# Attention block followed by a routed mixture-of-experts feed-forward layer

A Trainium2 kernel in raw Bass, and a series of changes to it. Each change is traced through the code, then its result is given.

A first block normalises `x`, transposes it through PSUM, computes router logits and builds the expert tables on the vector engine, then runs attention in `NS` = 8 passes, while GpSimd scatters token rows into `xg_rows` by expert slot. A second block runs the experts over `NF` = 70 tiles of 128 rows: `NG` = 38 routed tiles sorted by expert, then `NT` = 32 tiles for the shared expert. Per tile the tensor engine issues `up`, `h_turn` and `down`, with `down(g - 1)` placed after `up(g)`, and the vector engine reads each `down` out of `bank[6]`. GpSimd stages and splits each expert's weights into one of two sets, `e % 2`; `w_split` tells the tensor engine how many experts are ready, and `y_ps`, compared with an entry of `end_tab`, tells GpSimd when a set may be rewritten. Inside a block, ordering between engines comes from explicit semaphores.

## The inputs

The reference program's inputs, by name, type and shape:

~~~text
L0_attn_x: float32 [1, 4096, 256]
L0_attn_wq: float32 [256, 256]
L0_attn_wk: float32 [256, 256]
L0_attn_wv: float32 [256, 256]
L0_attn_wgq: float32 [256, 128]
L0_attn_wgk: float32 [256, 128]
L0_attn_wgv: float32 [256, 128]
L0_attn_r_out_w: float32 [128, 256]
L0_attn_gate_local_w: float32 [16, 16]
L0_attn_gate_remote_w: float32 [16, 16]
L0_attn_w_out: float32 [256, 256]
L0_ffn_Wr: float32 [8, 256]
L0_ffn_W1: float32 [8, 1024, 256]
L0_ffn_W2: float32 [8, 256, 1024]
L0_ffn_W3: float32 [8, 1024, 256]
~~~

## The kernel

This version passes the check below. Parts that the changes do not touch are left out, as marked.

~~~python
from contextlib import ExitStack
import concourse.bass as bass
from concourse import mybir
ALU = mybir.AluOpType
ACT = mybir.ActivationFunctionType
AX = mybir.AxisListType
F32 = mybir.dt.float32
F32R = mybir.dt.float32r
BF16 = mybir.dt.bfloat16
I32 = mybir.dt.int32
P = 128
D = 256
KD = D // P
S = 4096
NT = S // P
SUP = 4
NS = NT // SUP
SW = SUP * P
H, HD = 16, 16
VW = HD + 1
GH = 8
NL = 64
W = 64
KW = W + P
E = 8
R = E - 1
FF = 1024
FT = FF // P
NG = (S + R * (P - 1)) // P
NF = NG + NT
NEG = -1.0e30
EPS = 1e-5
def moe_block(nc, x, wq, wk, wv, wgq, wgk, wgv, r_out, gate_l, gate_r, w_out, wr_t, w1_t, w3_t, w2_t, out):
    xn_rows = nc.dram_tensor("xn_rows", (S, D), F32, kind="Internal").ap()
    xg_rows = nc.dram_tensor("xg_rows", (NG * P, D), F32, kind="Internal").ap()
    yg_rows = nc.dram_tensor("yg_rows", (NG * P, D), F32, kind="Internal").ap()
    with ExitStack() as ctx:
        def sb(name, shape, dt=F32, c=ctx):
            return c.enter_context(nc.sbuf_tensor(name, shape, dt))
        def sem(name):
            return ctx.enter_context(nc.semaphore(name))
        bank = [ctx.enter_context(nc.psum_tensor(f"bank{i}", [P, 512], F32)) for i in range(8)]
# ... lines 43 to 49 left out
        par_tab = sb("par_tab", [1, NF + 2], I32)
        end_tab = sb("end_tab", [1, 8], I32)
        names = """consts x_in w_in x_norm_d x_norm_t xn_out xt_ps xt_dve xt_act lg_ps lg_sb rstd_a rstd_d
            wprep pool_zero pooled zero_out rt_exp rt_oh rt_pre rt_done gk_ps gk_done gmats
            x_split proj_ps proj_a proj_d s_ps s_sub p_exp pt_ps pt_a pt_d pv o_a cmb1 xr_ps xr_a rem_ps
            cmb2 yt_ps yt_a o_ps o_d mx_done
            tl_in sc_out stage st_done w_split xin xt2_ps xh2 xl2 u_ps silu h_sb ht_ps hh hl y_ps y_sb y_out gath fin gt out_done""".split()
        m = {n: sem("q_" + n) for n in names}
        x_in = [sem(f"q_x_in{j}") for j in range(2)]
# ... lines 59 to 65 left out
        class Chain:
            def __init__(self, eng, s):
                self.eng, self.s, self.n, self.base, self.per, self.it = eng, s, 0, 0, 0, None
            def link(self, ins):
                self.n += 1
                ins.then_inc(self.s, 1)
                v = self.base + self.n
                self.eng.wait_ge(self.s, v if self.it is None else self.it * self.per + v)
            def loop(self, it, per):
                self.it, self.per, self.base, self.n = it, per, self.base + self.n, 0
            def done(self, times):
                assert self.n == self.per, self.n
                self.base, self.n, self.it = self.base + times * self.per, 0, None
        att = ExitStack()
        with att:
            def sa(name, shape, dt=F32):
                return sb(name, shape, dt, att)
# ... lines 83 to 92 left out
            NW = 2 * D + D + P + D
            QC, KC, GC, VC = 0, 2 * D, 3 * D, 3 * D + P
# ... lines 95 to 109 left out
            XW = W + SW + W
# ... lines 111 to 145 left out
            ntl = sa("ntl", [P, R])
            st_e = sa("st_e", [P, R + 1])
            ge = sa("ge", [1, R - 1, NF + 2])
            rtf = sa("rtf", [1, 2, NF + 2])
            slotf = sa("slotf", [P, NT])
            tl = [sa(f"tl{j}", [P, D]) for j in range(4)]
            LAG = 2
            UN = 5
            NU = SUP * UN
            STEPS = NU + 7
            def unit(n):
                return n // UN, (0, -1, 1, 2, 3)[n % UN]
            def tail(n):
                q = n - (UN - 1) - LAG - 1
                return (q // UN, q % UN) if q >= 0 and q // UN < SUP and q % UN < 4 else None
            xr = x.rearrange("(t p) d -> p t d", p=P)
            blk = nc.Block()
            with blk as block:
                @block.sync
                def _(sp):
# ... lines 166 to 179 left out
                    sp.dma_start(xg_rows.rearrange("(g p) d -> p g d", p=P),
                                 zrow[:].rearrange("p (o d) -> p o d", o=1).broadcast_to([P, NG, D])).then_inc(m["zero_out"], 16)
                    with sp.Fori(0, NS // 2) as i:
                        for j in range(2):
# ... lines 184 to 193 left out
                def _(g):
                    ch = Chain(g, pch)
                    G = nc.gpsimd
# ... lines 197 to 232 left out
                    ch.link(G.iota(gidx[:], pattern=[[1, NF + 2]], base=0, channel_multiplier=0, allow_small_or_imprecise_dtypes=True))
                    ch.link(G.tensor_scalar(last[:], gidx[:], float(NG), None, ALU.is_ge))
                    G.memset(wh[:, :, 0:2 * D].bitcast(F32), 0.0)
                    G.memset(wl[:, :, 0:2 * D].bitcast(F32), 0.0).then_inc(m["consts"], 1)
# ... lines 237 to 248 left out
                    G.memset(gw[:], 0.0).then_inc(m["wprep"], 1)
                    g.wait_ge(m["xt_dve"], NS)
                    with g.Fori(0, NS) as s:
                        G.tensor_copy(xh[:], xnt[:, :, bass.ds(s * SW, XW)]).then_inc(m["x_split"], 1)
                        g.wait_ge(m["x_split"], s * 2 + 1)
                        G.tensor_tensor(tick[:, 2:3], zrow[:, 0:1], zrow[:, 0:1], ALU.add)
                        G.tensor_tensor(xl[:], xnt[:, :, bass.ds(s * SW, XW)], xh[:].bitcast(F32), ALU.subtract).then_inc(m["x_split"], 1)
                        g.wait_ge(m["proj_ps"], s * 13 + 13)
                        G.tensor_tensor(tick[:, 1:2], zrow[:, 0:1], zrow[:, 0:1], ALU.add)
                    g.wait_ge(m["rt_done"], 1)
                    g.wait_ge(m["zero_out"], 16)
                    for t in range(NT):
                        g.wait_ge(tl_in[t % 4], 16 * (t // 4 + 1))
                        G.indirect_dma_start(xg_rows, bass.IndirectOffsetOnAxis(slot[:, t:t + 1], 0), tl[t % 4][:], None).then_inc(sc_out[t % 4], 16)
                    for j in range(4):
                        g.wait_ge(sc_out[j], 16 * (NT // 4))
                @block.tensor
                def _(pe):
                    T = nc.tensor
                    pe.wait_ge(m["consts"], 1)
                    with pe.Fori(0, NS // 2) as i:
                        for j in range(2):
                            pe.wait_ge(m["x_norm_t"], i * 2 + (j + 1))
                            if j:
                                pe.wait_ge(m["xt_dve"], i * 2 + 1)
                            for k in range(KD):
                                for t in range(SUP):
                                    last_ = T.transpose(bank[k][:, P * t:P * t + P], xn_t[j][:, t, P * k:P * k + P], ident[:])
                            last_.then_inc(m["xt_ps"], 1)
                            pe.wait_ge(m["xt_act"], i * 2 + (j + 1))
                            pe.wait_ge(m["w_in"], 16 * 11)
                            if j:
                                pe.wait_ge(m["lg_sb"], i * 2 + 1)
                            for t in range(SUP):
                                for k in range(KD):
                                    last_ = T.matmul(bank[2][:, E * t:E * t + E], xts[j][:, k, P * t:P * t + P], wrt[:, k, :],
                                                     start=(k == 0), stop=(k == KD - 1))
                            last_.then_inc(m["lg_ps"], 1)
                        pe.wait_ge(m["xt_dve"], i * 2 + 2)
                        pe.wait_ge(m["lg_sb"], i * 2 + 2)
                    pe.wait_ge(m["rt_oh"], 1)
                    T.matmul(bank[3][:, 0:R * NT], u_tri[:], oh[:].rearrange("p e t -> p (e t)"), start=True, stop=True)
                    T.matmul(bank[3][:, 256:256 + R * NT], ones[:], oh[:].rearrange("p e t -> p (e t)"), start=True, stop=True).then_inc(m["rt_pre"], 1)
                    pe.wait_ge(m["pooled"], 1)
                    for k in range(KD):
                        T.matmul(bank[4][:, 0:NL], wraw[:, k, 3 * D + P:3 * D + 2 * P], pool_t[:, k, 0, :], start=(k == 0), stop=(k == KD - 1))
                    for k in range(KD):
                        last_ = T.matmul(bank[4][:, 256:256 + P], pool_t[:, k, :, :].rearrange("p a n -> p (a n)"),
                                         wraw[:, k, 3 * D + 2 * P:3 * D + 3 * P], start=(k == 0), stop=(k == KD - 1))
                    last_.then_inc(m["gk_ps"], 1)
                    pe.wait_ge(m["wprep"], 1)
                    pe.wait_ge(m["gk_done"], 1)
                    def three(dst, stat_h, stat_l, mov_h, mov_l, ks):
                        n = 0
                        for k in ks:
                            for a, b in ((stat_h, mov_h), (stat_h, mov_l), (stat_l, mov_h)):
                                last_ = T.matmul(dst, a(k), b(k), start=(n == 0), stop=(n == 3 * len(ks) - 1))
                                n += 1
                        return last_
                    with pe.Fori(0, NS) as s:
                        pe.wait_ge(m["x_split"], s * 2 + 2)
                        wcol = lambda c: ((lambda k: wh[:, k, c:c + P]), (lambda k: wl[:, k, c:c + P]))
                        pieces = []
                        for b in range(2):
                            for g2 in range(2):
                                pieces.append((QC + D * b + P * g2, W, SW))
                        pieces += [(KC, W, SW), (KC + P, W, SW)]
                        for n_, (c, x0, w_) in enumerate(pieces):
                            three(bank[n_][:, 0:w_], *wcol(c), lambda k: xh[:, k, x0:x0 + w_], lambda k: xl[:, k, x0:x0 + w_],
                                  range(KD)).then_inc(m["proj_ps"], 1)
                        for g2 in range(2):
                            last_ = three(bank[6][:, W * g2:W * g2 + W], *wcol(KC + P * g2), lambda k: xh[:, k, 0:W], lambda k: xl[:, k, 0:W], range(KD))
                        last_.then_inc(m["proj_ps"], 1)
                        three(bank[7][:], *wcol(GC), lambda k: xh[:, k, W:W + SW], lambda k: xl[:, k, W:W + SW], range(KD)).then_inc(m["proj_ps"], 1)
                        for c in range(SUP + 1):
                            if c % 2 == 0:
                                pe.wait_ge(m["proj_a"], s * 7 + (c // 2 + 1))
                            else:
                                pe.wait_ge(m["proj_d"], s * 6 + (c // 2 + 1))
                            three(bank[c][:, 0:D], lambda k: xh[:, k, P * c:P * c + P], lambda k: xl[:, k, P * c:P * c + P],
                                  lambda k: wh[:, k, VC:VC + D], lambda k: wl[:, k, VC:VC + D], range(KD)).then_inc(m["proj_ps"], 1)
                        pe.wait_ge(m["proj_a"], s * 7 + 7)
                        pe.wait_ge(m["proj_d"], s * 6 + 6)
                        for n in range(STEPS):
                            if n < NU:
                                i, u = unit(n)
                                if u < 0:
                                    if i >= 2:
                                        pe.wait_ge(m["o_d"], s * SUP + i - 1)
                                    elif i == 1:
                                        pe.wait_ge(m["s_sub"], s * NU + n - UN + 1)
# ... lines 340 to 395 left out
                            if tail(n):
# ... lines 397 to 409 left out
                                else:
# ... lines 411 to 413 left out
                                    last_.then_inc(m["o_ps"], 1)
                        pe.wait_ge(m["o_d"], s * SUP + SUP)
                @block.vector
                def _(v):
                    V = nc.vector
                    ch = Chain(v, dch)
                    v.wait_ge(m["consts"], 1)
                    with v.Fori(0, NS // 2) as i:
                        ch.loop(i, 2 * 2)
                        for j in range(2):
# ... lines 424 to 438 left out
                            for k in range(KD):
                                ins = V.tensor_copy(xnt[:, k, bass.ds(i * (2 * SW) + (W + SW * j), SW)], bank[k][:])
                            ins.then_inc(m["xt_dve"], 1)
                            v.wait_ge(m["lg_ps"], i * 2 + (j + 1))
                            V.tensor_copy(logit[:, bass.ds(i * (2 * SUP) + SUP * j, SUP), :],
                                          bank[2][:, 0:SUP * E].rearrange("p (t e) -> p t e", e=E)).then_inc(m["lg_sb"], 1)
                        for j in range(2):
                            v.wait_ge(xn_out[j], i * 16 + 16)
                        ch.done(NS // 2)
                    v.wait_ge(m["lg_sb"], NS)
                    bc = lambda a, n: a.rearrange("p (t o) -> p t o", o=1).broadcast_to([P, NT, n])
                    be = lambda a: a.rearrange("p (e o) -> p e o", o=1).broadcast_to([P, R, NT])
                    ch.link(V.tensor_reduce(lmx[:], logit[:], AX.X, ALU.max))
                    V.tensor_tensor(le[:], logit[:], bc(lmx[:], E), ALU.subtract).then_inc(m["rt_exp"], 1)
                    v.wait_ge(m["rt_exp"], 2)
                    ch.link(V.tensor_reduce(lsum[:], le[:], AX.X, ALU.add))
                    ch.link(V.reciprocal(lsum[:], lsum[:]))
                    ch.link(V.tensor_tensor(le[:], le[:], bc(lsum[:], E), ALU.mult))
# ... lines 457 to 460 left out
                    V.tensor_tensor(oh[:].rearrange("p e t -> p t e"), eq[:], bc(lmx[:], R), ALU.is_equal).then_inc(m["rt_oh"], 1)
                    ch.link(V.tensor_tensor(lsum[:], le[:, :, 0], p1[:], ALU.add))
                    ch.link(V.tensor_scalar(lsum[:], lsum[:], 1e-9, None, ALU.max))
                    ch.link(V.reciprocal(lsum[:], lsum[:]))
                    V.tensor_tensor(gate0[:], le[:, :, 0], lsum[:], ALU.mult)
# ... lines 466 to 471 left out
                    for sh in (1, 2, 4, 8, 16):
                        V.tensor_copy(cum[1 - a][:, :, 0:sh], cum[a][:, :, 0:sh])
                        ch.link(V.tensor_tensor(cum[1 - a][:, :, sh:], cum[a][:, :, sh:], cum[a][:, :, 0:NT - sh], ALU.add))
                        a = 1 - a
                    ch.link(V.tensor_tensor(cnt[:], cum[a][:, :, NT - 1:NT].broadcast_to([P, R, NT]),
                                            it128[:].rearrange("p (o t) -> p o t", o=1).broadcast_to([P, R, NT]), ALU.is_gt))
                    V.memset(st_e[:], 0.0)
                    ch.link(V.tensor_reduce(ntl[:], cnt[:], AX.X, ALU.add))
                    for e in range(R):
                        ch.link(V.tensor_tensor(st_e[:, e + 1:e + 2], st_e[:, e:e + 1], ntl[:, e:e + 1], ALU.add))
                    ch.link(V.tensor_tensor(cum[a][:], cum[a][:], tot, ALU.subtract))
                    ch.link(V.tensor_tensor(pre[:], pre[:], cum[a][:], ALU.add))
                    ch.link(V.scalar_tensor_tensor(out=pre[:], in0=be(st_e[:, 0:R]), scalar=float(P), in1=pre[:], op0=ALU.mult, op1=ALU.add))
                    ch.link(V.tensor_tensor(pre[:], pre[:], oh[:], ALU.mult))
                    ch.link(V.tensor_reduce(slotf[:], pre[:].rearrange("p e t -> p t e"), AX.X, ALU.add))
                    V.tensor_copy(slot[:], slotf[:])
                    ch.link(V.tensor_tensor(ge[:], gidx[:].rearrange("p (o g) -> p o g", o=1).broadcast_to([1, R - 1, NF + 2]),
                                            st_e[0:1, 1:R].rearrange("p (e o) -> p e o", o=1).broadcast_to([1, R - 1, NF + 2]), ALU.is_ge))
                    ch.link(V.tensor_reduce(rtf[:, 0, :], ge[:].rearrange("p e g -> p g e"), AX.X, ALU.add))
                    V.tensor_tensor(rtf[:, 0, :], rtf[:, 0, :], last[:], ALU.add)
                    ch.link(V.tensor_tensor(ge[:, 0:3, :], ge[:, 0:6:2, :], ge[:, 1:6:2, :], ALU.subtract))
                    ch.link(V.tensor_reduce(rtf[:, 1, :], ge[:, 0:3, :].rearrange("p e g -> p g e"), AX.X, ALU.add))
                    ch.link(V.tensor_tensor(rtf[:, 1, :], rtf[:, 1, :], last[:], ALU.add))
                    V.tensor_scalar(end_tab[0:1, 0:R], st_e[0:1, 1:R + 1], 1.0, None, ALU.add)
                    V.tensor_copy(rank_tab[:], rtf[:, 0, :])
                    V.tensor_copy(par_tab[:], rtf[:, 1, :]).then_inc(m["rt_done"], 1)
                    v.wait_ge(m["xt_dve"], NS)
                    for k in range(KD):
                        ins = V.tensor_reduce(pool_t[:, k, 0, :], xnt[:, k, W:W + S].rearrange("p (n c) -> p n c", n=NL), AX.X, ALU.add)
                    ch.link(ins)
                    ch.link(V.tensor_scalar(pool_t[:, :, 0, :], pool_t[:, :, 0, :], 1.0 / (S // NL), None, ALU.mult))
                    V.tensor_copy(pool_t[:, :, 1, :], pool_t[:, :, 0, :]).then_inc(m["pooled"], 1)
                    v.wait_ge(m["gk_ps"], 1)
                    V.tensor_tensor(gkbd[:], bank[4][:, 0:NL].rearrange("p (o n) -> p o n", o=1).broadcast_to([P, GH, NL]),
                                    hmask[:].rearrange("p (h o) -> p h o", o=1).broadcast_to([P, GH, NL]), ALU.mult)
                    pm = pmask[:].rearrange("p (a b o) -> p a b o", a=1, o=1)
                    gv4 = gvbd[:].rearrange("p (a b) v -> p a b v", b=2)
                    for b in range(2):
                        V.tensor_scalar(gv4[:, :, b, 0:HD], bank[4][:, 256:256 + P].rearrange("p (a b d) -> p a b d", b=2, d=HD)[:, :, b, :],
                                        pmask[:, b:b + 1], None, ALU.mult)
                    V.tensor_copy(gv4[:, :, :, HD:VW], pm.broadcast_to([P, 4, 2, 1])).then_inc(m["gk_done"], 1)
                    v.wait_ge(m["wprep"], 1)
                    v.wait_ge(m["w_in"], 16 * 11)
                    for g2 in range(2):
                        for j in range(2):
                            ins = V.tensor_scalar(gw[:, g2, H * j + GH * g2:H * j + GH * g2 + GH], hmask[:], gw_raw[:, g2, j:j + 1], None, ALU.mult)
                    ins.then_inc(m["gmats"], 1)
                    with v.Fori(0, NS) as s:
                        ch.loop(s, 5 * SUP)
                        def maxes(n):
                            return sum(1 if unit(k)[1] < 0 else 2 for k in range(n))
# ... lines 523 to 533 left out
                        for n in range(STEPS):
# ... lines 535 to 569 left out
                            if n - (UN - 1) - LAG >= 0 and (n - (UN - 1) - LAG) % UN == 0 and (n - (UN - 1) - LAG) // UN < SUP:
# ... lines 571 to 573 left out
                                r3 = osb[:, 272:408].rearrange("p (h v) -> p h v", v=VW)
                                V.tensor_scalar(gsg[:], gsg[:], 1.0, None, ALU.add)
                                V.reciprocal(rcp[:, 0:H], o3[:, :, HD])
                                ch.link(V.reciprocal(rcp[:, H:H + GH], r3[:, :, HD]))
# ... lines 578 to 581 left out
                            if tail(n):
                                i, stage = tail(n)
                                if stage == 1:
                                    v.wait_ge(m["rem_ps"], s * SUP + i + 1)
                                    ch.link(V.tensor_tensor(mix[:], bank[7][:, 0:D].rearrange("p (h d) -> p h d", d=HD),
                                                            gsg[:, 1, :].rearrange("p (h o) -> p h o", o=1).broadcast_to([P, H, HD]), ALU.mult))
                                    V.tensor_tensor(mix[:], mix[:], loc[:], ALU.add).then_inc(m["cmb2"], 1)
                                elif stage == 3:
                                    v.wait_ge(m["o_ps"], s * SUP + i + 1)
                                    at_ = acc[:, bass.ds(s * SUP + i, 1), :].rearrange("p o d -> p (o d)")
                                    V.tensor_tensor(at_, bank[7][:, 0:D], at_, ALU.add).then_inc(m["o_d"], 1)
                        ch.done(NS)
                @block.scalar
                def _(a):
                    A = nc.scalar
# ... lines 597 to 651 left out
        with ffn:
            def sf(name, shape, dt=F32):
                return sb(name, shape, dt, ffn)
# ... lines 655 to 672 left out
            with blk2 as block:
                @block.sync
                def _(sp):
                    def load(g, j, rows):
                        sp.dma_start(xin[j][:], rows).then_inc(xin_in[j], 16)
                    load(0, 0, xg_rows[0:P, :])
                    load(1, 1, xg_rows[P:2 * P, :])
                    with sp.Fori(0, NG // 2 - 1) as i:
                        for j in range(2):
                            sp.wait_ge(m["xt2_ps"], i * 2 + (j + 1))
                            load(None, j, xg_rows[bass.ds(i * (2 * P) + (2 + j) * P, P), :])
                            sp.wait_ge(m["y_sb"], i * 2 + (j + 1))
                            sp.dma_start(yg_rows[bass.ds(i * (2 * P) + j * P, P), :], ysb[j][:]).then_inc(y_out[j], 16)
                    for j in range(2):
                        sp.wait_ge(m["xt2_ps"], NG - 1 + j)
                        load(None, j, xn_rows[j * P:j * P + P, :])
                        sp.wait_ge(m["y_sb"], NG - 1 + j)
                        sp.dma_start(yg_rows[(NG - 2 + j) * P:(NG - 1 + j) * P, :], ysb[j][:]).then_inc(y_out[j], 16)
                    with sp.Fori(0, NT // 2 - 1) as i:
                        for j in range(2):
                            sp.wait_ge(m["xt2_ps"], i * 2 + (NG + j + 1))
                            load(None, j, xn_rows[bass.ds(i * (2 * P) + (2 + j) * P, P), :])
                            sp.wait_ge(m["y_sb"], i * 2 + (NG + j + 1))
                            sp.dma_start(out[bass.ds(i * (2 * P) + j * P, P), :], ysb[j][:]).then_inc(y_out[j], 16)
                    for j in range(2):
# ... lines 698 to 702 left out
                def _(a):
                    A = nc.scalar
# ... lines 705 to 707 left out
                    def x_hi(g):
                        a.wait_ge(m["xt2_ps"], g + 1)
                        A.copy(fxh[:].rearrange("p k t -> p (k t)"), bank[7][:, 0:D]).then_inc(m["xh2"], 1)
                    def body(g, nxt):
                        for q in range(2):
                            a.wait_ge(m["u_ps"], g * 2 + (q + 1))
                            A.activation(sl[:, q, :], bank[2 * q][:], ACT.Silu).then_inc(m["silu"], 1)
                        if nxt:
                            x_hi(g + 1)
                        a.wait_ge(m["ht_ps"], g + 1)
                        for q in range(2):
                            A.copy(hth[:, 512 * q:512 * q + 512], bank[4 + q][:]).then_inc(m["hh"], 1)
# ... lines 720 to 722 left out
                        for j in range(2):
                            body(i * 2 + (1 + j), True)
                    body(NF - 1, False)
                @block.gpsimd
                def _(g):
                    G = nc.gpsimd
                    w1v = w1_t.rearrange("e (k p) f -> e p k f", p=P)
                    w3v = w3_t.rearrange("e (k p) f -> e p k f", p=P)
                    w2v = w2_t.rearrange("e (k p) n -> e p k n", p=P)
                    stores = [0]
                    def stage(e):
                        G.dma_start(st13[:, :, 0, :], w1v[e]).then_inc(m["stage"], 16)
                        G.dma_start(st13[:, :, 1, :], w3v[e]).then_inc(m["stage"], 16)
                        G.dma_start(st2[:], w2v[e]).then_inc(m["stage"], 16)
                    G.memset(gtick0[:], 0.0).then_inc(m["gt"], 1)
                    g.wait_ge(m["gt"], 1)
                    stage(0)
                    for e in range(E):
                        b = e % 2
                        if e >= 2:
                            g.wait_ge(m["y_ps"], g.value_load(end_tab[0:1, e - 2:e - 1], min_val=1, max_val=NG + 1))
                            G.tensor_tensor(gtick[:], gtick0[:], gtick0[:], ALU.add)
                        g.wait_ge(m["stage"], 48 * (e + 1))
                        G.tensor_copy(w13h[:, b], st13[:]).then_inc(m["st_done"], 1)
                        G.tensor_copy(w2h[:, b], st2[:]).then_inc(m["st_done"], 1)
                        g.wait_ge(m["st_done"], 4 * e + 2)
                        G.tensor_tensor(w13l[:, b], st13[:], w13h[:, b].bitcast(F32), ALU.subtract).then_inc(m["st_done"], 1)
                        G.tensor_tensor(w2l[:, b], st2[:], w2h[:, b].bitcast(F32), ALU.subtract).then_inc(m["st_done"], 1)
                        g.wait_ge(m["st_done"], 4 * e + 4)
                        if e + 1 < E:
                            stage(e + 1)
                        G.memset(gat[0][0:1, 0:1], 0.0).then_inc(m["w_split"], 1)
                    for j in range(2):
                        g.wait_ge(y_out[j], 16 * (NG // 2))
                    g.wait_ge(m["w_split"], E)
                    for t in range(NT):
                        if t >= 4:
                            g.wait_ge(m["fin"], t - 3)
                        G.indirect_dma_start(gat[t % 4][:], None, yg_rows, bass.IndirectOffsetOnAxis(slot[:, t:t + 1], 0)).then_inc(gath[t % 4], 16)
                @block.tensor
                def _(pe):
                    T = nc.tensor
                    def x_turn(pair, j):
                        pe.wait_ge(xin_in[j], pair * 16 + 16)
                        for k in range(KD):
                            last_ = T.transpose(bank[7][:, P * k:P * k + P], xin[j][:, P * k:P * k + P], ident[:])
                        last_.then_inc(m["xt2_ps"], 1)
                    def up(g, first):
                        rank = pe.value_load(rank_tab[0:1, bass.ds(g, 1)], min_val=0, max_val=E - 1)
                        par = pe.value_load(par_tab[0:1, bass.ds(g, 1)], min_val=0, max_val=1)
                        pe.wait_ge(m["w_split"], rank + 1)
                        pe.wait_ge(m["xh2"], g + 1)
                        pe.wait_ge(m["xl2"], g + 1)
                        for q in range(2):
                            if not first:
                                pe.wait_ge(m["h_sb"], g * 2 + (q - 1))
                            cnt_ = [0, 0]
                            for k in range(KD):
                                for st_, wt in ((fxh, w13h), (fxh, w13l), (fxl, w13h)):
                                    for ab in range(2):
                                        cnt_[ab] += 1
                                        last_ = T.matmul(bank[2 * q + ab][:], st_[:, k, :],
                                                         wt[:, bass.ds(par, 1), k, ab, 512 * q:512 * q + 512].rearrange("p o f -> p (o f)"),
                                                         start=(cnt_[ab] == 1), stop=(cnt_[ab] == 3 * KD))
                            last_.then_inc(m["u_ps"], 1)
                    def h_turn(g):
                        pe.wait_ge(m["h_sb"], g * 2 + 2)
                        for c in range(FT):
                            last_ = T.transpose(bank[4 + c // 4][:, P * (c % 4):P * (c % 4) + P], hs[:, P * c:P * c + P], ident[:])
                        last_.then_inc(m["ht_ps"], 1)
                    def down(g, first):
                        par = pe.value_load(par_tab[0:1, bass.ds(g, 1)], min_val=0, max_val=1)
                        pe.wait_ge(m["hl"], g * 2 + 2)
                        if not first:
                            pe.wait_ge(m["y_sb"], g)
                        n = 0
                        for c in range(FT):
                            for st_, wt in ((hth, w2h), (hth, w2l), (htl, w2h)):
                                last_ = T.matmul(bank[6][:, 0:D], st_[:, P * c:P * c + P], wt[:, bass.ds(par, 1), c, :].rearrange("p o n -> p (o n)"),
                                                 start=(n == 0), stop=(n == 3 * FT - 1))
                                n += 1
                        last_.then_inc(m["y_ps"], 1)
                    pe.sem_inc(m["y_ps"], 1)
                    x_turn(0, 0)
                    up(0, True)
                    x_turn(0, 1)
                    h_turn(0)
                    up(1, False)
                    x_turn(1, 0)
                    down(0, True)
                    h_turn(1)
                    with pe.Fori(0, (NF - 4) // 2) as i:
                        for j in range(2):
                            g = i * 2 + (2 + j)
                            up(g, False)
                            x_turn(i + 1 + j, (j + 1) % 2)
                            down(g - 1, False)
                            h_turn(g)
                    up(NF - 2, False)
                    x_turn(NF // 2 - 1, 1)
                    down(NF - 3, False)
                    h_turn(NF - 2)
                    up(NF - 1, False)
                    down(NF - 2, False)
                    h_turn(NF - 1)
                    down(NF - 1, False)
                @block.vector
                def _(v):
                    V = nc.vector
                    def x_lo(g):
                        v.wait_ge(m["xh2"], g + 1)
                        V.tensor_tensor(fxl[:].rearrange("p k t -> p (k t)"), bank[7][:, 0:D], fxh[:].rearrange("p k t -> p (k t)").bitcast(F32), ALU.subtract).then_inc(m["xl2"], 1)
                    def front(g, nxt):
                        for q in range(2):
                            v.wait_ge(m["silu"], g * 2 + (q + 1))
                            V.tensor_tensor(hs[:, 512 * q:512 * q + 512], sl[:, q, :], bank[2 * q + 1][:], ALU.mult).then_inc(m["h_sb"], 1)
                        if nxt:
                            x_lo(g + 1)
                    def back(g):
                        for q in range(2):
                            v.wait_ge(m["hh"], g * 2 + (q + 1))
                            V.tensor_tensor(htl[:, 512 * q:512 * q + 512], bank[4 + q][:], hth[:, 512 * q:512 * q + 512].bitcast(F32), ALU.subtract).then_inc(m["hl"], 1)
                    def routed_out(g, j, pair, ring):
                        v.wait_ge(m["y_ps"], g + 2)
                        if ring:
                            v.wait_ge(y_out[j], pair * 16)
                        V.tensor_copy(ysb[j][:], bank[6][:, 0:D]).then_inc(m["y_sb"], 1)
                    def final_out(t, j, q, quad, half):
                        at_ = acc[:, bass.ds(t, 1), :].rearrange("p o d -> p (o d)")
                        v.wait_ge(gath[q], quad * 16 + 16)
                        V.scalar_tensor_tensor(out=at_, in0=gat[q][:], scalar=gate1[:, bass.ds(t, 1)], in1=at_, op0=ALU.mult, op1=ALU.add).then_inc(m["fin"], 1)
                        v.wait_ge(m["fin"], t + 1)
                        v.wait_ge(m["y_ps"], t + (NG + 2))
                        v.wait_ge(y_out[j], half * 16 + (NG // 2) * 16)
                        V.scalar_tensor_tensor(out=ysb[j][:], in0=bank[6][:, 0:D], scalar=gate0[:, bass.ds(t, 1)], in1=at_, op0=ALU.mult, op1=ALU.add).then_inc(m["y_sb"], 1)
                    x_lo(0)
                    front(0, True)
                    back(0)
                    for g in (1, 2):
                        front(g, True)
                        routed_out(g - 1, (g - 1) % 2, 0, False)
                        back(g)
                    with v.Fori(0, (NG - 2) // 2) as i:
                        for j in range(2):
                            g = i * 2 + (3 + j)
                            front(g, True)
                            routed_out(g - 1, j % 2, i + 1, True)
                            back(g)
                    with v.Fori(0, (NT - 4) // 4) as i:
                        for j in range(4):
                            t = i * 4 + j
                            front(t + (NG + 1), True)
                            final_out(t, j % 2, j, i, i * 2 + j // 2)
                            back(t + (NG + 1))
                    for t in range(NT - 4, NT - 1):
                        front(t + NG + 1, t + NG + 1 < NF - 1)
                        final_out(t, t % 2, t % 4, t // 4, t // 2)
                        back(t + NG + 1)
                    final_out(NT - 1, 1, 3, NT // 4 - 1, NT // 2 - 1)
def kernel(**inputs):
# ... lines 883 to 899 left out
    for name, v in feed.items():
        v = _np.ascontiguousarray(v)
        arrays[f"in_{name}"] = v
        args.append(nc.dram_tensor(f"in_{name}", v.shape, _mybir.dt.from_np(v.dtype), kind="ExternalInput").ap())
    args.append(nc.dram_tensor("out_y", (S, D), _mybir.dt.float32, kind="ExternalOutput").ap())
# ... lines 905 to 908 left out
~~~

## The check

Each version is built for the chip and then run in the instruction-level simulator with its race detector on. The run must end, and the outputs must be finite and agree with the reference within bounds. A version can fail by a data race (a PSUM bank conflict among them), a semaphore race, a deadlock, NaN or inf, wrong values, a read of memory that it has not written, or a refusal by the build. The simulator fills memory that was never written with NaN and refuses most reads of bytes that still belong to an earlier tile.

## Change 1, to the kernel above

~~~diff
--- before.py
+++ after.py
@@ -492,7 +492,7 @@
                     ch.link(V.tensor_tensor(ge[:, 0:3, :], ge[:, 0:6:2, :], ge[:, 1:6:2, :], ALU.subtract))
                     ch.link(V.tensor_reduce(rtf[:, 1, :], ge[:, 0:3, :].rearrange("p e g -> p g e"), AX.X, ALU.add))
                     ch.link(V.tensor_tensor(rtf[:, 1, :], rtf[:, 1, :], last[:], ALU.add))
-                    V.tensor_scalar(end_tab[0:1, 0:R], st_e[0:1, 1:R + 1], 1.0, None, ALU.add)
+                    V.tensor_copy(end_tab[0:1, 0:R], st_e[0:1, 1:R + 1])
                     V.tensor_copy(rank_tab[:], rtf[:, 0, :])
                     V.tensor_copy(par_tab[:], rtf[:, 1, :]).then_inc(m["rt_done"], 1)
                     v.wait_ge(m["xt_dve"], NS)
@@ -740,7 +740,7 @@
                     for e in range(E):
                         b = e % 2
                         if e >= 2:
-                            g.wait_ge(m["y_ps"], g.value_load(end_tab[0:1, e - 2:e - 1], min_val=1, max_val=NG + 1))
+                            g.wait_ge(m["y_ps"], g.value_load(end_tab[0:1, e - 2:e - 1], min_val=0, max_val=NG) + 1)
                             G.tensor_tensor(gtick[:], gtick0[:], gtick0[:], ALU.add)
                         g.wait_ge(m["stage"], 48 * (e + 1))
                         G.tensor_copy(w13h[:, b], st13[:]).then_inc(m["st_done"], 1)
@@ -802,7 +802,6 @@
                                                  start=(n == 0), stop=(n == 3 * FT - 1))
                                 n += 1
                         last_.then_inc(m["y_ps"], 1)
-                    pe.sem_inc(m["y_ps"], 1)
                     x_turn(0, 0)
                     up(0, True)
                     x_turn(0, 1)
@@ -843,7 +842,7 @@
                             v.wait_ge(m["hh"], g * 2 + (q + 1))
                             V.tensor_tensor(htl[:, 512 * q:512 * q + 512], bank[4 + q][:], hth[:, 512 * q:512 * q + 512].bitcast(F32), ALU.subtract).then_inc(m["hl"], 1)
                     def routed_out(g, j, pair, ring):
-                        v.wait_ge(m["y_ps"], g + 2)
+                        v.wait_ge(m["y_ps"], g + 1)
                         if ring:
                             v.wait_ge(y_out[j], pair * 16)
                         V.tensor_copy(ysb[j][:], bank[6][:, 0:D]).then_inc(m["y_sb"], 1)
@@ -852,7 +851,7 @@
                         v.wait_ge(gath[q], quad * 16 + 16)
                         V.scalar_tensor_tensor(out=at_, in0=gat[q][:], scalar=gate1[:, bass.ds(t, 1)], in1=at_, op0=ALU.mult, op1=ALU.add).then_inc(m["fin"], 1)
                         v.wait_ge(m["fin"], t + 1)
-                        v.wait_ge(m["y_ps"], t + (NG + 2))
+                        v.wait_ge(m["y_ps"], t + (NG + 1))
                         v.wait_ge(y_out[j], half * 16 + (NG // 2) * 16)
                         V.scalar_tensor_tensor(out=ysb[j][:], in0=bank[6][:, 0:D], scalar=gate0[:, bass.ds(t, 1)], in1=at_, op0=ALU.mult, op1=ALU.add).then_inc(m["y_sb"], 1)
                     x_lo(0)
~~~

This change drops the opening `pe.sem_inc` on `y_ps`, lowers the vector engine's `y_ps` thresholds by one, and moves the plus one from `end_tab` to GpSimd's wait. Two things are to be checked: whether `routed_out` and `final_out` wait for exactly the `down` whose bank they read, and whether the count GpSimd awaits is reachable before `w_split` rises for expert e.

`down(g)` ends in `last_.then_inc(m["y_ps"], 1)`. With the `pe.sem_inc` gone, `y_ps` counts finished `down` calls alone and stands at g + 1 after `down(g)`. `routed_out(g)` waits for g + 1. `final_out(t)` reads tile `NG + t` and waits for t + `NG` + 1, which for t = 0 is 39, the count after `down(38)`. In return `down(g)` waits for `y_sb` of g before it rewrites `bank[6]`. Each reader waits for exactly its own `down`.

Let st be `st_e[e-1]`, now the loaded value. GpSimd waits for st + 1, the end of `down(st)`. Expert e-2's last tile is st - 1, so set `e % 2` is free by then.

The tensor engine issues `up(st + 1)` ahead of `down(st)`. Tiles st and st + 1 both have rank e-1 when that expert owns two tiles, which takes more than 128 tokens; an even share of 4,096 tokens over seven experts is 585. Their `up` calls ask `w_split` for e, a count that iteration e-1 has already raised, so unless the routing is skewed far from that share the awaited count is reached.

Verdict: it passes the check.

Result: the version passed the check.

## Change 2, to the kernel above

This one passes the check and is taken as given; a later change starts from it.

~~~diff
--- before.py
+++ after.py
@@ -284,8 +284,6 @@
                                     last_ = T.matmul(bank[2][:, E * t:E * t + E], xts[j][:, k, P * t:P * t + P], wrt[:, k, :],
                                                      start=(k == 0), stop=(k == KD - 1))
                             last_.then_inc(m["lg_ps"], 1)
-                        pe.wait_ge(m["xt_dve"], i * 2 + 2)
-                        pe.wait_ge(m["lg_sb"], i * 2 + 2)
                     pe.wait_ge(m["rt_oh"], 1)
                     T.matmul(bank[3][:, 0:R * NT], u_tri[:], oh[:].rearrange("p e t -> p (e t)"), start=True, stop=True)
                     T.matmul(bank[3][:, 256:256 + R * NT], ones[:], oh[:].rearrange("p e t -> p (e t)"), start=True, stop=True).then_inc(m["rt_pre"], 1)
@@ -307,6 +305,7 @@
                         return last_
                     with pe.Fori(0, NS) as s:
                         pe.wait_ge(m["x_split"], s * 2 + 2)
+                        pe.wait_ge(m["o_d"], s * SUP)
                         wcol = lambda c: ((lambda k: wh[:, k, c:c + P]), (lambda k: wl[:, k, c:c + P]))
                         pieces = []
                         for b in range(2):
@@ -492,7 +491,7 @@
                     ch.link(V.tensor_tensor(ge[:, 0:3, :], ge[:, 0:6:2, :], ge[:, 1:6:2, :], ALU.subtract))
                     ch.link(V.tensor_reduce(rtf[:, 1, :], ge[:, 0:3, :].rearrange("p e g -> p g e"), AX.X, ALU.add))
                     ch.link(V.tensor_tensor(rtf[:, 1, :], rtf[:, 1, :], last[:], ALU.add))
-                    V.tensor_scalar(end_tab[0:1, 0:R], st_e[0:1, 1:R + 1], 1.0, None, ALU.add)
+                    V.tensor_copy(end_tab[0:1, 0:R], st_e[0:1, 1:R + 1])
                     V.tensor_copy(rank_tab[:], rtf[:, 0, :])
                     V.tensor_copy(par_tab[:], rtf[:, 1, :]).then_inc(m["rt_done"], 1)
                     v.wait_ge(m["xt_dve"], NS)
@@ -740,7 +739,7 @@
                     for e in range(E):
                         b = e % 2
                         if e >= 2:
-                            g.wait_ge(m["y_ps"], g.value_load(end_tab[0:1, e - 2:e - 1], min_val=1, max_val=NG + 1))
+                            g.wait_ge(m["y_ps"], g.value_load(end_tab[0:1, e - 2:e - 1], min_val=0, max_val=NG) + 1)
                             G.tensor_tensor(gtick[:], gtick0[:], gtick0[:], ALU.add)
                         g.wait_ge(m["stage"], 48 * (e + 1))
                         G.tensor_copy(w13h[:, b], st13[:]).then_inc(m["st_done"], 1)
~~~

## Change 3, on top of change 2

~~~diff
--- before.py
+++ after.py
@@ -284,6 +284,8 @@
                                     last_ = T.matmul(bank[2][:, E * t:E * t + E], xts[j][:, k, P * t:P * t + P], wrt[:, k, :],
                                                      start=(k == 0), stop=(k == KD - 1))
                             last_.then_inc(m["lg_ps"], 1)
+                        pe.wait_ge(m["xt_dve"], i * 2 + 2)
+                        pe.wait_ge(m["lg_sb"], i * 2 + 2)
                     pe.wait_ge(m["rt_oh"], 1)
                     T.matmul(bank[3][:, 0:R * NT], u_tri[:], oh[:].rearrange("p e t -> p (e t)"), start=True, stop=True)
                     T.matmul(bank[3][:, 256:256 + R * NT], ones[:], oh[:].rearrange("p e t -> p (e t)"), start=True, stop=True).then_inc(m["rt_pre"], 1)
@@ -305,7 +307,6 @@
                         return last_
                     with pe.Fori(0, NS) as s:
                         pe.wait_ge(m["x_split"], s * 2 + 2)
-                        pe.wait_ge(m["o_d"], s * SUP)
                         wcol = lambda c: ((lambda k: wh[:, k, c:c + P]), (lambda k: wl[:, k, c:c + P]))
                         pieces = []
                         for b in range(2):
~~~

This change puts the `xt_dve` and `lg_sb` waits back at the end of the tensor engine's transpose and logit loop and removes the `o_d` wait opening the projection loop. Two things are to be checked: whether each pass rewrites `bank[0]` to `bank[2]` only after their readers finish, and whether the projections of pass s start only after the last `o_d` of pass s-1.

The transpose loop runs `NS // 2` = 4 passes with two halves each. The vector engine raises `xt_dve` after copying `bank[0]` and `bank[1]` into `xnt`, and `lg_sb` after copying `bank[2]` into `logit`. For j = 1 the tensor engine waits for i * 2 + 1 on both. The restored waits ask for i * 2 + 2, so the copies of j = 1 finish before the next pass writes. `xt_act` is awaited for each half before its logit matmuls. When the restored waits are reached, both `lg_ps` increments of the pass have been issued, so they hold back nothing that the copies need. Every rewrite follows its readers.

`tail(n)` gives stage 3 at n = 10, 15, 20 and 25, so the vector engine raises `o_d` four times a pass, each time after reading `bank[7]`. Pass s-1 closes with `pe.wait_ge(m["o_d"], s * SUP + SUP)` at its own index, which is 4s. The removed wait asked for the same 4s on the same queue, and 0 in the first pass. The projections of pass s still follow the last `o_d` of pass s-1.

Verdict: it passes the check.

Result: the version passed the check.

## Change 4, on top of change 1

~~~diff
--- before.py
+++ after.py
@@ -492,7 +492,7 @@
                     ch.link(V.tensor_tensor(ge[:, 0:3, :], ge[:, 0:6:2, :], ge[:, 1:6:2, :], ALU.subtract))
                     ch.link(V.tensor_reduce(rtf[:, 1, :], ge[:, 0:3, :].rearrange("p e g -> p g e"), AX.X, ALU.add))
                     ch.link(V.tensor_tensor(rtf[:, 1, :], rtf[:, 1, :], last[:], ALU.add))
-                    V.tensor_copy(end_tab[0:1, 0:R], st_e[0:1, 1:R + 1])
+                    V.tensor_scalar(end_tab[0:1, 0:R], st_e[0:1, 1:R + 1], 1.0, None, ALU.add)
                     V.tensor_copy(rank_tab[:], rtf[:, 0, :])
                     V.tensor_copy(par_tab[:], rtf[:, 1, :]).then_inc(m["rt_done"], 1)
                     v.wait_ge(m["xt_dve"], NS)
@@ -740,7 +740,7 @@
                     for e in range(E):
                         b = e % 2
                         if e >= 2:
-                            g.wait_ge(m["y_ps"], g.value_load(end_tab[0:1, e - 2:e - 1], min_val=0, max_val=NG) + 1)
+                            g.wait_ge(m["y_ps"], g.value_load(end_tab[0:1, e - 2:e - 1], min_val=0, max_val=NG))
                             G.tensor_tensor(gtick[:], gtick0[:], gtick0[:], ALU.add)
                         g.wait_ge(m["stage"], 48 * (e + 1))
                         G.tensor_copy(w13h[:, b], st13[:]).then_inc(m["st_done"], 1)
~~~

This change adds one to `end_tab` again on the vector engine and removes the plus one from GpSimd's `y_ps` wait, leaving that `value_load` bounded by 0 and `NG`. Two things are to be checked: whether every loaded `end_tab` value lies within those bounds, and whether the awaited `y_ps` count can be reached without expert e's weights.

GpSimd loads `end_tab[0:1, e - 2:e - 1]` for e = 2 to 7, that is `st_e[1] + 1` to `st_e[6] + 1`. Each expert's tile count is its token count divided by 128 and rounded up, so `st_e[6]`, the sum over six experts, is at most (4096 + 6 * 127) // 128 = 37. The loaded values lie between 1 and 38, and `NG` is 38. All are within the bounds.

Let st be `st_e[e-1]`. The version it starts from has no `pe.sem_inc`, so `y_ps` is g + 1 after `down(g)`, and the awaited st + 1 is the end of `down(st)`. Expert e-2's last tile is st - 1, so its reads of set `e % 2` are over.

In the tensor engine's order `up(st + 1)` precedes `down(st)`. Both tiles have rank e-1 when that expert owns more than 128 tokens; an even share of 4,096 over seven is 585. `up` then asks `w_split` for e, which iteration e-1 has raised. Unless the routing is skewed far from that share, expert e's weights are not needed, and GpSimd goes on.

Verdict: it passes the check.

Result: the version passed the check.

## Change 5, to the kernel above

~~~diff
--- before.py
+++ after.py
@@ -492,7 +492,7 @@
                     ch.link(V.tensor_tensor(ge[:, 0:3, :], ge[:, 0:6:2, :], ge[:, 1:6:2, :], ALU.subtract))
                     ch.link(V.tensor_reduce(rtf[:, 1, :], ge[:, 0:3, :].rearrange("p e g -> p g e"), AX.X, ALU.add))
                     ch.link(V.tensor_tensor(rtf[:, 1, :], rtf[:, 1, :], last[:], ALU.add))
-                    V.tensor_scalar(end_tab[0:1, 0:R], st_e[0:1, 1:R + 1], 1.0, None, ALU.add)
+                    V.tensor_copy(end_tab[0:1, 0:R], st_e[0:1, 1:R + 1])
                     V.tensor_copy(rank_tab[:], rtf[:, 0, :])
                     V.tensor_copy(par_tab[:], rtf[:, 1, :]).then_inc(m["rt_done"], 1)
                     v.wait_ge(m["xt_dve"], NS)
~~~

This change writes `end_tab` as a plain copy of `st_e` instead of `st_e` plus one, leaving GpSimd's `value_load` and the opening `pe.sem_inc` on `y_ps` as they were. Two things are to be checked: whether every loaded `end_tab` value lies between 1 and `NG + 1`, and whether expert e-2's last `down` has finished reading `w2h` and `w2l` before GpSimd rewrites them.

GpSimd loads entries 0 to 5, now `st_e[1]` to `st_e[6]`. Six experts fill at most (4096 + 6 * 127) // 128 = 37 tiles, below `NG + 1` = 39, and `st_e[1]` is at least 1 once a token picks the first routed expert. The bounds do not decide.

Let st be `st_e[e-1]`; expert e-2's last tile is st - 1. `pe.sem_inc` puts `y_ps` at 1 before any `down`, so `down(g)` leaves g + 2 and `down(st - 1)` leaves st + 1. GpSimd now awaits only st, which `down(st - 2)` reaches. After that the tensor engine still has `h_turn(st - 1)`, `up(st)` and then `down(st - 1)`, and `up(st)` asks `w_split` only for e, raised in iteration e-1.

Meanwhile GpSimd copies expert e into `w13h` and `w2h` of the same set. `w13h` is safe, because `up(st - 1)` precedes `down(st - 2)` and matmuls complete in program order. The first matmul of `down(st - 1)` reads `w2h` with no wait covering that write: a data race. `w2l` is exposed too, but is written and read after `w2h`.

Verdict: it fails with a data race.

Result: the version failed with a data race.

~~~text
RaceCondition: Single-core race (core 0)
READ(w2h) without proper synchronization with prior op WRITE(w2h) which is Pool instruction #143, but this READ is only synchronized with Pool instructions through #140.
Prior Instruction I-2501 :  PL TensorCopy out=[dt.float32r@w2h_set:[[4096, 128], [1, 2048]]] in=[dt.float32@st2_set:[[2048, 128], [1, 2048]]]  update:S[q_st_done]++1
Current Instruction I-3266 :  PE Matmult out=[dt.float32@bank6_set:[[512, 128], [1, 256]]] in=[dt.float32r@w2h_set:R[PE_tmp_3264][[4096, 128], [1, 256]], dt.float32r@hth_set:[[1024, 128], [1, 128]]] start_tensor_calc=True stop_tensor_calc=False tile_size=(128, 128) tile_position=(0, 0) 
~~~

## Change 6, to the kernel above

~~~diff
--- before.py
+++ after.py
@@ -740,7 +740,7 @@
                     for e in range(E):
                         b = e % 2
                         if e >= 2:
-                            g.wait_ge(m["y_ps"], g.value_load(end_tab[0:1, e - 2:e - 1], min_val=1, max_val=NG + 1))
+                            g.wait_ge(m["y_ps"], g.value_load(end_tab[0:1, e - 2:e - 1], min_val=0, max_val=NG) + 1)
                             G.tensor_tensor(gtick[:], gtick0[:], gtick0[:], ALU.add)
                         g.wait_ge(m["stage"], 48 * (e + 1))
                         G.tensor_copy(w13h[:, b], st13[:]).then_inc(m["st_done"], 1)
~~~

This change makes GpSimd wait for one more than the loaded `end_tab` value on `y_ps` and sets the `value_load` bounds to 0 and `NG`, leaving the `end_tab` write unchanged. Two things are to be checked: whether the awaited `y_ps` count can be reached before `w_split` rises for expert e, and whether every loaded `end_tab` value is at most `NG`.

`end_tab[e - 2]` holds st + 1, where st is `st_e[e-1]`, and GpSimd now waits for st + 2. `pe.sem_inc` puts `y_ps` at 1, so `down(g)` leaves g + 2 and the awaited count is the end of `down(st)`. Expert e-2's last tile is st - 1; matmuls complete in program order, so every read of set `e % 2` is over before the rewrite.

The tensor engine's order puts `up(st + 1)` before `down(st)`. Tiles st and st + 1 both have rank e-1 when that expert owns two tiles, more than 128 tokens; an even share of 4,096 tokens over seven experts is 585. Their `up` calls wait for `w_split` of e, which iteration e-1 has raised, so unless the routing is skewed far from that share `down(st)` runs without expert e's weights.

The loaded entries are `st_e[1] + 1` to `st_e[6] + 1`, since e stops at 7. Six experts fill at most (4096 + 6 * 127) // 128 = 37 tiles, so the largest entry is 38, which equals `NG`. Every load is in bounds.

Verdict: it passes the check.

Result: the version passed the check.
